# A change to a kernel

A Trainium2 kernel in Tile for eight cores. Each change is traced through the code before it is run; then its result is given, and at the end why.

## The inputs

From the reference program:

~~~python
kernel_name = 'mk_adj_resnorm_d4_adj_r2_f2558d'
~~~

The reference program's inputs, by name, type and shape, before any split over the cores:

~~~text
x: bfloat16 [4096, 128]
adj: bfloat16 [4096, 4096]
L0_gnn_W: bfloat16 [128, 128]
L0_gnn_a: bfloat16 [256, 1]
L1_gnn_gcn_w: bfloat16 [128, 128]
L1_gnn_gcn_b: bfloat16 [128]
L1_gnn_ln_g: bfloat16 [128]
L1_gnn_ln_b: bfloat16 [128]
L1_gnn_w_in: bfloat16 [128, 512]
L1_gnn_conv_w: bfloat16 [256, 4]
L1_gnn_conv_b: bfloat16 [256]
L1_gnn_w_xp: bfloat16 [256, 40]
L1_gnn_w_dt: bfloat16 [8, 256]
L1_gnn_b_dt: bfloat16 [256]
L1_gnn_A_log: bfloat16 [256, 16]
L1_gnn_D_skip: bfloat16 [256]
L1_gnn_w_out: bfloat16 [256, 128]
L2_gnn_W: bfloat16 [128, 128]
L2_gnn_b: bfloat16 [128]
L3_gnn_h0: bfloat16 [4096, 128]
L3_gnn_a: bfloat16 [256, 1]
L3_gnn_temp: bfloat16 [5]
~~~

## The kernel

This version passes the check below. Parts that the changes do not touch are left out, as marked.

~~~python
import concourse.bass as bass
from concourse import mybir
from concourse.masks import make_identity
A = mybir.AluOpType
F = mybir.ActivationFunctionType
AX = mybir.AxisListType
BF = mybir.dt.bfloat16
F32 = mybir.dt.float32
I32 = mybir.dt.int32
GROUPS = [list(range(8))]
SAFE = 18.0
def input_shard_spec():
    return {"L3_gnn_h0": (("core_a", "core_b", "hbm"), None)}
def kernel(tc, ins, outs):
    nc = tc.nc
    out = outs[0]
    x_in, adj = ins["x"], ins["adj"]
    sb = tc.sbuf_pool(name="sb", bufs=1)
    psp = tc.psum_pool(name="psp", bufs=1)
    with sb as sp, psp as pp:
        K = Kern(tc, nc, sp, pp, ins, out)
        K.run()
class Kern:
    def __init__(self, tc, nc, sp, pp, ins, out):
        self.tc, self.nc, self.sp, self.pp, self.ins, self.out = tc, nc, sp, pp, ins, out
    def sb(self, shape, dt=BF, name=None, tag=None, bufs=None):
        kw = {}
        if tag is not None:
            kw["tag"] = tag
        if bufs is not None:
            kw["bufs"] = bufs
        return self.sp.tile(shape, dt, name=name or tag, **kw)
    def ps(self, bank, shape, dt=F32, name=None, bufs=None):
        kw = {} if bufs is None else {"bufs": bufs}
        return self.pp.tile(shape, dt, name=name or bank, tag=bank, **kw)
    def gather(self, dst, src):
        tc = self.tc
        with tc.collective(replica_groups=GROUPS, shared_outs=[dst], sems=1) as cc:
            (s,) = cc.sems
            inc = cc.remote_dma_broadcast_einops(dst, src, remote_sem=s, repeat="R p f -> S p R f")
            cc.wait_inc(s, inc, acquire=[dst])
    def gathers(self, pairs):
        tc = self.tc
        with tc.collective(replica_groups=GROUPS, shared_outs=[d for d, _, _ in pairs], sems=len(pairs)) as cc:
            sems = list(cc.sems)
            incs = [cc.remote_dma_broadcast_einops(v, src, remote_sem=s, **pat) for s, (d, src, (v, pat)) in zip(sems, pairs)]
            for s, inc, (d, _, _) in zip(sems, incs, pairs):
                cc.wait_inc(s, inc, acquire=[d])
    def ag(self, dst, src):
        return (dst, src, (dst, dict(repeat="R p f -> S p R f")))
    def warm(self, bank, n):
        t = self.ps(bank, [128, 512], F32, name="warm")
        for k in range(n):
            self.nc.tensor.matmul(t[:], self.idb[:], self.mask[:, k, :], start=True, stop=True)
    def ln_stats(self, v, h, o=None):
        nc = self.nc
        st = self.sb([128, 2, 6], F32, tag="ln_st", name="ln_st", bufs=2)
        mv = self.sb([128, 2, 2], F32, tag="ln_mv", name="ln_mv", bufs=2)
        o = 2 * h if o is None else o
        for m in range(2):
            nc.vector.bn_stats(st[:, m, :], v[:, o + m, :])
        for m in range(2):
            nc.vector.bn_aggr(mv[:, m, :], st[:, m, :])
        return mv
    def ln_rstd(self, mv):
        nc = self.nc
        rs = self.sb([128, 2], F32, tag="ln_rs", name="ln_rs", bufs=2)
        nc.scalar.activation(rs[:], mv[:, :, 1], F.Ln, bias=self.eps[:])
        nc.scalar.activation(rs[:], rs[:], F.Exp, scale=-0.5)
        return rs
    def ln_shift(self, mv, rs):
        nm = self.sb([128, 2], F32, tag="ln_nm", name="ln_nm", bufs=2)
        self.nc.vector.scalar_tensor_tensor(nm[:], mv[:, :, 0], -1.0, rs[:], A.mult, A.mult)
        return nm
    def prep_rows(self, S1_ps):
        nc = self.nc
        R = self.sb([128, 512], BF, tag="R", name="R")
        nc.scalar.activation(R[:], S1_ps[:], F.Exp, scale=0.8)
        S1 = self.sb([128, 512], F32, tag="hs1", name="S1", bufs=2)
        nc.vector.tensor_copy(S1[:], S1_ps[:])
        self.am = self.sb([128, 3], F32, tag="am", name="am")
        nc.vector.tensor_reduce(self.am[:, 2:3], S1[:], AX.X, A.max, apply_absolute_value=True)
        self.R, self.S1 = R, S1
        self.colv = self.sb([128, 5, 32], F32, tag="colv", name="colv")
    def prep_cols(self, lo, hi, slot):
        nc, cv = self.nc, self.colv
        s2 = cv[:, 0, lo:hi]
        nc.scalar.activation(cv[:, 1, lo:hi], s2, F.Exp)
        nc.scalar.activation(cv[:, 2, lo:hi], s2, F.Exp, scale=0.2)
        nc.vector.tensor_scalar(cv[:, 3, lo:hi], s2, 0.8, None, A.mult)
        nc.vector.tensor_scalar(cv[:, 4, lo:hi], s2, 0.2, None, A.mult)
        nc.vector.tensor_reduce(self.am[:, slot:slot + 1], s2, AX.X, A.max, apply_absolute_value=True)
    def range_flag(self):
        return self.range_test(self.range_max())
    def range_max(self):
        nc = self.nc
        am1 = self.sb([128, 1], F32, tag="am1", name="am1")
        nc.vector.tensor_reduce(am1[:], self.am[:], AX.X, A.max)
        amT = self.ps("b7", [1, 128], F32, name="amT")
        nc.tensor.transpose(amT[:], am1[:], self.idf[:])
        return amT
    def range_test(self, amT):
        nc = self.nc
        amx = self.sb([1, 1], F32, tag="amx", name="amx")
        nc.vector.tensor_reduce(amx[:], amT[:], AX.X, A.max)
        flag = self.sb([1, 1], I32, tag="flag", name="flag")
        nc.vector.tensor_scalar(flag[:], amx[:], SAFE, None, A.is_gt)
        return flag
    def score_act(self, pt, k):
        cv = self.colv
        tmp = self.sb([128, 512], F32, tag="dA2", name="ptmp", bufs=3)
        self.nc.scalar.activation(tmp[:], self.S1[:], F.Relu, bias=cv[:, 3, k:k + 1], scale=0.8)
        self.nc.scalar.activation(pt[:, k, :], tmp[:], F.Exp, bias=cv[:, 4, k:k + 1])
    def score_dve(self, pt, k):
        cv = self.colv
        self.nc.vector.tensor_scalar(pt[:, k, :], self.R[:], cv[:, 1, k:k + 1], cv[:, 2, k:k + 1], A.mult, A.max)
    def score_mask(self, eng, pt, mview, q, lo, hi):
        if hi > lo:
            for a, b, mv in mview(q, lo, hi):
                eng.tensor_tensor(pt[:, 4 * q + a:4 * q + b, :], pt[:, 4 * q + a:4 * q + b, :], mv, A.mult)
    def safe_scores(self, pt, mview, big):
        nc = self.nc
        V = nc.vector
        s2b = lambda q: self.colv[:, 0, 4 * q:4 * q + 4].unsqueeze(2).to_broadcast([128, 4, 512])
        run = self.sb([128, 512], F32, tag="dB", name="fb_run", bufs=3)
# ... lines 126 to 131 left out
            m1 = self.sb([128, 512], F32, tag="dB", name="fb_m", bufs=3)
            V.tensor_reduce(m1[:], t[:].rearrange("p a f -> p f a"), AX.X, A.max)
            V.tensor_tensor(run[:], run[:], m1[:], A.max)
        mx = self.sb([128, 512], F32, tag="dB", name="fb_mx", bufs=3)
# ... lines 136 to 147 left out
    def safe_sums(self, out, pt, rhs, K, gram=None):
        nc = self.nc
        V, T = nc.vector, nc.tensor
# ... lines 151 to 155 left out
        ts = self.sb([128, 512], F32, tag="dB", name="fb_ts", bufs=3)
        V.tensor_copy(ts[:], tT[:])
        ds = self.sb([128, 512], F32, tag="dB", name="fb_ds", bufs=3)
# ... lines 159 to 164 left out
            qs = self.sb([128, 512], F32, tag="dB", name="fb_qs", bufs=3)
# ... lines 166 to 174 left out
    def run(self):
        tc, nc, ins = self.tc, self.nc, self.ins
        sb, ps = self.sb, self.ps
        x_in, adj = ins["x"], ins["adj"]
        nc.scalar.preload_act_table_set("natural_log_exp_and_others")
        V, S, G, T = nc.vector, nc.scalar, nc.gpsimd, nc.tensor
        ET = mybir.EngineType
        with tc.manual_schedule(engines={ET.PE, ET.Activation, ET.DVE, ET.Pool, ET.SP}):
# ... lines 183 to 208 left out
            idb = sb([128, 128], BF, name="idb")
            self.idb = idb
            ones = sb([128, 128], BF, name="ones")
            orow = sb([1, 256], BF, name="orow")
            onesm = sb([128, 128], BF, name="onesm")
            cen = sb([128, 128], BF, name="cen")
            eps = sb([128, 1], F32, name="eps")
            self.eps = eps
            one_c = sb([128, 1], F32, name="one_c")
# ... lines 218 to 220 left out
            w = {}
            def load(name, shape, ap, dt=BF, tag=None):
                t = sb(shape, dt, name="w_" + name, tag=tag)
                with nc.allow_non_contiguous_dma(reason="small"):
                    nc.sync.dma_start(t[:], ap)
                w[name] = t
                return t
# ... lines 228 to 235 left out
            load("gcn_b", [128, 1], col("L1_gnn_gcn_b"))
            load("ln_g", [128, 1], col("L1_gnn_ln_g"))
            load("ln_b", [128, 1], col("L1_gnn_ln_b"))
            load("conv_b", [1, 256], row("L1_gnn_conv_b"))
            load("b_dt", [1, 256], row("L1_gnn_b_dt"))
            load("D", [128, 2], col2("L1_gnn_D_skip"))
            alog = sb([128, 2, 2], BF, name="alog")
# ... lines 243 to 256 left out
            WT = sb([128, 128], name="WT")
# ... lines 258 to 264 left out
            s2_ps = ps("b7", [128, 32], F32, name="s2_ps")
# ... lines 266 to 297 left out
            def l0_sums(ks, ns):
                for k in ks:
                    for n in ns:
                        T.matmul(hp_ps[n // 2][:, n % 2, :], pt[:, k, n * 128:(n + 1) * 128], Wh[:, k, 0:129], start=(k == 0 and n % 2 == 0), stop=(k == 31), skip_group_check=True)
# ... lines 302 to 313 left out
            V.tensor_scalar(xm[:], xl[:], 1.0, None, A.subtract)
            selr = sb([128, 2, 128], name="selr")
            V.tensor_copy(selr[:].rearrange("a h (d n) -> a h d n", n=16), idf[:, 0:16].rearrange("a (h d) -> a h d", h=2).unsqueeze(3).to_broadcast([128, 2, 8, 16]))
            wk = sb([128, 4, 256], name="wk", tag="wk")
            for k in range(4):
                G.tensor_tensor(wk[:, k, :], w["w_in"][:, 0:256], w["conv_w"][:, 0, :, k], A.mult)
            rden = sb([128, 4], F32, tag="rden", name="rden")
            eh = sb([128, 4, 128], F32, tag="f_b", name="eh")
            hr0 = sb([128, 4, 128], F32, tag="f_a", name="hr0")
# ... lines 323 to 333 left out
            def elu(h):
                V.scalar_tensor_tensor(v0[:, sl2[h], :], hr0[:, sl2[h], :], 0.0, xm[:, sl2[h], :], A.max, A.add)
                V.scalar_tensor_tensor(v0[:, sl2[h], :], eh[:, sl2[h], :], 1.0, v0[:, sl2[h], :], A.min, A.add)
            mvs, lns = [None, None], [None, None]
            def ln_apply(v, out, h, rs):
                for m in range(2):
                    V.tensor_scalar(out[:, m, :], v[:, 2 * h + m, :], mvs[h][:, m, 0:1], rs[:, m:m + 1], A.subtract, A.mult)
# ... lines 341 to 355 left out
            Asc = sb([128, 2, 2], F32, name="Asc")
            S.activation(Asc[:], alog[:], F.Exp)
            V.tensor_scalar(Asc[:], Asc[:], -1.0, None, A.mult)
            lng = sb([128, 1], F32, name="lng")
            V.tensor_copy(lng[:], w["ln_g"][:])
            lnb = sb([128, 1], F32, name="lnb")
            V.tensor_copy(lnb[:], w["ln_b"][:])
            gcb = sb([128, 1], F32, name="gcb")
            V.tensor_copy(gcb[:], w["gcn_b"][:])
            Dsk = sb([128, 2], F32, name="Dsk")
            V.tensor_copy(Dsk[:], w["D"][:])
            wBC = sb([128, 2, 2, 8, 16], name="wBC")
            for c in range(2):
                for j in range(2):
                    V.tensor_copy(wBC[:, c, j], w["w_xp"][:, c, 8 + 16 * j:24 + 16 * j].unsqueeze(1).to_broadcast([128, 8, 16]))
            self.warm("b6", 18)
            hm = sb([128, 1], F32, name="hm")
            self.first_core_flag(hm, ones)
            co = sb([128, 5], F32, name="co")
            S.activation(co[:], w["temp"][:], F.Exp, scale=-1.0)
            V.tensor_scalar(co[:], co[:], 1.0, None, A.add)
            V.reciprocal(co[:], co[:])
# ... lines 378 to 394 left out
            def l1_agg(ch, lo, hi):
                for e in range(lo, hi):
                    gh, r_, m = order[e]
                    lw = xg1[:, gh, r_, m * 128:(m + 1) * 128]
                    k = 4 * r_ + 2 * gh + m
                    if ch == 0:
                        T.matmul(ag_ps[0][:], lw, adjX[:, k, 0:272], start=(e == 0), stop=(e == 31))
                    else:
                        T.matmul(ag_ps[1][:], lw, adjT[:, k, 256:512], start=(e == 0), stop=(e == 31))
            hn = sb([128, 520], BF, tag="hn", name="hn")
# ... lines 405 to 407 left out
            NN = (259, 256)
            a1 = two(lambda h: sb([128, 259], BF, tag="h_c", name="a1", bufs=2))
            hr = two(lambda h: sb([128, 259], BF, tag="h_a", name="hr", bufs=2))
            rsd = two(lambda h: sb([128, 259], F32, tag="rsd", name="rsd", bufs=2))
            sg = [sb([128, 2, 256], F32, tag=t, name="sg") for t in ("f_a", "f_c")]
            sp_ = [sb([128, 2, 256], F32, tag=t, name="sp_") for t in ("f_b", "sz")]
            dtu = two(lambda h: sb([128, 2, 2, 256], BF, name="dtu", tag="hC", bufs=2))
            BCs = two(lambda h: sb([128, 2, 256], BF, name="BCs", tag="BCs", bufs=2))
            P = {}
            def st_a1(h):
                S.copy(a1[h][:, 0:NN[h]], ag_ps[0][:, 13:272] if h == 0 else ag_ps[1][:])
            def st_gcn(h):
                P["h", h] = ps("b%d" % (2 + h), [128, 259], F32, name="h_ps")
                T.matmul(P["h", h][:, 0:NN[h]], w["gcn_w"][:], a1[h][:, 0:NN[h]], start=True, stop=True)
            def st_relu(h):
                V.tensor_scalar(hr[h][:, 0:NN[h]], P["h", h][:, 0:NN[h]], gcb[:], 0.0, A.add, A.max)
            def st_cen(h):
                P["c", h] = ps("b%d" % (4 + h), [128, 259], F32, name="hc_ps")
                T.matmul(P["c", h][:, 0:NN[h]], cen[:], hr[h][:, 0:NN[h]], start=True, stop=True)
            def st_sq(h):
                P["q", h] = sb([128, 259], BF, tag="h_c", name="hq", bufs=2)
                S.activation(P["q", h][:, 0:NN[h]], P["c", h][:, 0:NN[h]], F.Square)
            def st_var(h):
                P["v", h] = ps("b%d" % (2 + h), [128, 259], F32, name="var_ps")
                T.matmul(P["v", h][:, 0:NN[h]], onesm[:], P["q", h][:, 0:NN[h]], start=True, stop=True)
            def st_rstd(h):
                S.activation(rsd[h][:, 0:NN[h]], P["v", h][:, 0:NN[h]], F.Ln, bias=eps[:])
                S.activation(rsd[h][:, 0:NN[h]], rsd[h][:, 0:NN[h]], F.Exp, scale=-0.5)
            def st_hn(h):
                hv = hn[:, 259 * h:259 * h + NN[h]]
                V.tensor_tensor(hv, P["c", h][:, 0:NN[h]], rsd[h][:, 0:NN[h]], A.mult)
                V.tensor_scalar(hv, hv, lng[:], lnb[:], A.mult, A.add)
                if h == 0:
                    V.tensor_scalar(hn[:, 0:3], hn[:, 0:3], hm[:], None, A.mult)
            def st_xc(h):
                xc_ps = P["x", h] = ps("b%d" % (6 + h), [128, 2, 256], F32, name="xc_ps")
                for c in range(2):
                    T.matmul(xc_ps[:, c, :], w["conv_b"][:, c * 128:(c + 1) * 128], orow[:, 0:256], start=True, stop=False, skip_group_check=True)
                    for k in range(4):
                        T.matmul(xc_ps[:, c, :], wk[:, k, c * 128:(c + 1) * 128], hn[:, 256 * h + k:256 * h + k + 256], start=False, stop=(k == 3), skip_group_check=True)
            def st_sig(h):
                S.activation(sg[h][:], P["x", h][:], F.Exp, scale=-1.0)
                S.activation(sg[h][:], sg[h][:], F.Ln, bias=one_c[:])
                S.activation(sg[h][:], sg[h][:], F.Exp, scale=-1.0)
            def st_u(h):
                V.tensor_tensor(u[:, h], P["x", h][:], sg[h][:], A.mult)
            def st_dt(h):
                dt_ps = P["d", h] = ps("b%d" % (4 + h), [128, 2, 256], F32, name="dt_ps")
                for co_ in range(2):
                    T.matmul(dt_ps[:, co_, :], w["b_dt"][:, co_ * 128:(co_ + 1) * 128], orow[:, 0:256], start=True, stop=False, skip_group_check=True)
                    for c in range(2):
                        T.matmul(dt_ps[:, co_, :], wdtc[:, c, co_ * 128:(co_ + 1) * 128], u[:, h, c, :], start=False, stop=(c == 1), skip_group_check=True)
            def st_bc(h):
                P["b", h] = ps("b%d" % h, [128, 2, 256], F32, name="BC_ps")
                for j in range(2):
                    for c in range(2):
                        T.matmul(P["b", h][:, j, :], wBC[:, c, j].rearrange("p d n -> p (d n)"), u[:, h, c, :], start=(c == 0), stop=(c == 1))
            def st_bcs(h):
                S.copy(BCs[h][:], P["b", h][:])
            def st_sp(h):
                S.activation(sp_[h][:], P["d", h][:], F.Exp)
                S.activation(sp_[h][:], sp_[h][:], F.Ln, bias=one_c[:])
            def st_dtu(h):
                V.scalar_tensor_tensor(dtu[h][:, :, 0, :], sp_[h][:], 88.0, P["d", h][:], A.min, A.max)
                V.tensor_tensor(dtu[h][:, :, 1, :], dtu[h][:, :, 0, :], u[:, h], A.mult)
            sz = sb([128, 2, 2, 256], BF, name="sz", tag="sz2")
            uds = sb([128, 2, 2, 256], BF, name="uds", tag="uds")
            zz = [sb([128, 2, 256], F32, tag="zz", name="zz") for t in range(2)]
            def st_z(h):
                z_ps = P["z", h] = ps("b%d" % (2 + h), [128, 2, 256], F32, name="z_ps")
                for c in range(2):
                    T.matmul(z_ps[:, c, :], w["w_in"][:, 256 + c * 128:256 + (c + 1) * 128], hn[:, 3 + 256 * h:259 + 256 * h], start=True, stop=True)
            def st_zsig(h):
                S.activation(zz[h][:], P["z", h][:], F.Exp, scale=-1.0)
                S.activation(zz[h][:], zz[h][:], F.Ln, bias=one_c[:])
                S.activation(zz[h][:], zz[h][:], F.Exp, scale=-1.0)
            def st_uds(h):
                V.tensor_tensor(sz[:, h], P["z", h][:], zz[h][:], A.mult)
                for c in range(2):
                    V.tensor_scalar(uds[:, h, c, :], u[:, h, c, :], Dsk[:, c:c + 1], None, A.mult)
                V.tensor_tensor(uds[:, h], uds[:, h], sz[:, h], A.mult)
            dum = lambda n: self.warm("b1", n)
            l1_agg(0, 0, 16)
            wxT_ps = ps("b3", [8, 2, 128], BF, name="wxT_ps")
            for c in range(2):
                T.transpose(wxT_ps[:, c, :], w["w_xp"][:, c, 0:8], idb[:])
            wxT = sb([8, 2, 128], name="wxT")
            V.tensor_copy(wxT[:], wxT_ps[:])
            l1_agg(0, 16, 32)
            wdtc_ps = ps("b4", [128, 2, 256], F32, name="wdtc_ps")
            for c in range(2):
                T.matmul(wdtc_ps[:, c, :], wxT[:, c, :], w["w_dt"][:], start=True, stop=True)
# ... lines 500 to 502 left out
            wdtc = sb([128, 2, 256], name="wdtc")
            S.copy(wdtc[:], wdtc_ps[:])
            ysel = sb([128, 2, 32], name="ysel")
# ... lines 506 to 511 left out
            st_cen(0); st_sq(0)
            l1_agg(1, 16, 23)
            st_var(0); st_rstd(0)
            l1_agg(1, 23, 32)
            st_a1(1); st_hn(0); st_gcn(1); st_relu(1)
            st_xc(0); st_cen(1); st_sq(1); st_sig(0)
            st_var(1); dum(4); st_rstd(1); st_u(0); st_hn(1)
            st_dt(0); st_bc(0); st_sp(0); st_xc(1); st_bcs(0); st_dtu(0)
            st_sig(1); st_z(0); dum(4); st_u(1); st_zsig(0)
            st_dt(1); st_bc(1); st_sp(1); st_bcs(1)
            st_uds(0); st_dtu(1)
            st_z(1); st_zsig(1); st_uds(1)
            a2a = lambda h: (dtr[0:16, h], dtu[h][:].rearrange("p c q t -> p (c q t)"), (dtr[0:16, h].rearrange("a r c q t -> a r (c q t)"), dict(rearrange="R (S a) f -> S a R f")))
            bcg = lambda h, j: self.ag(BCg[j][:, h], BCs[h][:, j, :])
            self.gathers([bcg(0, 0), bcg(0, 1), a2a(0), bcg(1, 0), a2a(1), bcg(1, 1)])
            ysend = sb([64, 8, 512], BF, name="ysend", tag="xg_b")
            units = [(R, c) for R in range(8) for c in range(2)]
            on_pool = (2, 5, 7, 10, 12)
            tl = {}
            g4 = lambda t: t[:].rearrange("p g (h t) -> p g h t", h=2)
            bc = lambda R, j: BCg[j][:, :, R, :].unsqueeze(1).to_broadcast([128, 2, 2, 256])
            def prep(i):
                R, c = units[i]
                ur = sb([128, 2, 512], BF, tag="ur", name="ur", bufs=2)
                dA = sb([128, 2, 512], F32, tag="dA2", name="dA", bufs=3)
                for hh in range(2):
                    ur_ps = ps("b%d" % (2 + 2 * (i % 2) + hh), [128, 512], F32, name="ur_ps")
                    T.matmul(ur_ps[:], selr[:, hh, :], dtr[:, :, R, c, 1, :], start=True, stop=True)
                    S.copy(ur[:, hh, :], ur_ps[:])
                for hh in range(2):
                    dr_ps = ps("b%d" % hh, [128, 512], F32, name="dr_ps")
                    T.matmul(dr_ps[:], selr[:, hh, :], dtr[:, :, R, c, 0, :], start=True, stop=True)
                    S.activation(dA[:, hh, :], dr_ps[:], F.Exp, scale=Asc[:, c, hh:hh + 1])
                dB = sb([128, 2, 512], BF, tag="dB", name="dB", bufs=3)
                (V if i == 0 else G).tensor_tensor(g4(dB), g4(ur), bc(R, 0), A.mult)
                tl[i] = (dA, dB)
            def main(i):
                R, c = units[i]
                dA, dB = tl[i]
                hs = sb([128, 2, 512], BF, tag="hs%d" % c, name="hs", bufs=2)
                for hh in range(2):
                    V.tensor_tensor_scan(hs[:, hh, :], dA[:, hh, :], dB[:, hh, :], 0.0 if R == 0 else tl["h", i - 2][:, hh, 511:512], A.mult, A.add)
                tl["h", i] = hs
            def post(i):
                R, c = units[i]
                if c == 0:
                    tl["y", R] = ps("b6", [64, 512], F32, name="y_ps")
                hC = sb([128, 2, 512], BF, tag="hC", name="hC", bufs=2)
                (G if i in on_pool else V).tensor_tensor(g4(hC), g4(tl["h", i]), bc(R, 1), A.mult)
                tl["c", i] = hC
            def ysum(i):
                R, c = units[i]
                y_ps, hC = tl["y", R], tl["c", i]
                for hh in range(2):
                    T.matmul(y_ps[32 * c:32 * c + 32, :], ysel[:, hh, :], hC[:, hh, :], start=(hh == 0), stop=(hh == 1), skip_group_check=True)
                if c == 1:
                    S.copy(ysend[:, R, :], y_ps[:])
            deg_ps = ps("b7", [128, 4], F32, name="deg")
            prep(0)
            prep(1)
            for i in range(15):
                main(i)
                if i + 2 < 16:
                    prep(i + 2)
                if i < 4:
                    for k in range(32):
                        T.matmul(deg_ps[:, i:i + 1], adjT[:, k, i * 128:(i + 1) * 128], ones[:, 0:1], start=(k == 0), stop=(k == 31))
                post(i)
                if i >= 1:
                    ysum(i - 1)
            dis = sb([128, 4], F32, name="dis")
            S.activation(dis[:], deg_ps[:], F.Ln, bias=one_c[:])
            S.activation(dis[:], dis[:], F.Exp, scale=-0.5)
            dA, dB = tl[15]
            hs = sb([128, 2, 512], BF, tag="hs1", name="hs", bufs=2)
            hC = sb([128, 2, 512], BF, tag="hC", name="hC", bufs=2)
            tl["c", 15] = hC
            for hh in range(2):
                V.tensor_tensor_scan(hs[:, hh, :], dA[:, hh, :], dB[:, hh, :], tl["h", 13][:, hh, 511:512], A.mult, A.add)
                V.tensor_tensor(hC[:, hh, :].rearrange("p (h t) -> p h t", h=2), hs[:, hh, :].rearrange("p (h t) -> p h t", h=2), BCg[1][:, :, 7, :], A.mult)
            ysum(14)
            ysum(15)
            yr = sb([128, 2, 512], BF, name="yr", tag="wk")
            mo_ps = [ps("b%d" % (4 + h), [128, 2, 128], F32, name="mo_ps") for h in range(2)]
            def mo_add(h, src, first, last):
                for m in range(2):
                    for c in range(2):
                        T.matmul(mo_ps[h][:, m, :], src(c)[:, m * 128:(m + 1) * 128], w["w_out"][:, c, :], start=(first and m == 0 and c == 0), stop=(last and c == 1), skip_group_check=True)
            for h in range(2):
                mo_add(h, lambda c: uds[:, h, c, :], True, False)
                for m in range(2):
                    T.matmul(mo_ps[h][:, m, :], idb[:], x1b[h][:, m, :], start=False, stop=False, skip_group_check=True)
                    T.matmul(mo_ps[h][:, m, :], idb[:], x1l[:, 2 * h + m, :], start=False, stop=False, skip_group_check=True)
# ... lines 605 to 637 left out
            def l2_agg(ch, lo, hi):
                for e in range(lo, hi):
                    gh, r_, m = order[e]
                    T.matmul(ag2_ps[ch][:], yg[:, gh, r_, m * 128:(m + 1) * 128], adjT[:, 4 * r_ + 2 * gh + m, ch * 256:(ch + 1) * 256], start=False, stop=(e == 31), skip_group_check=True)
# ... lines 642 to 651 left out
            def l2_out(h):
                for m in range(2):
                    T.matmul(o2_ps[h][:, m, :], a2[h][:, m * 128:(m + 1) * 128], w["W2"][:], start=True, stop=True)
            def l2_ln(h):
                for m in range(2):
                    V.scalar_tensor_tensor(t2[:, 2 * h + m, :], o2_ps[h][:, m, :], dis[:, 2 * h + m:2 * h + m + 1], w["b2"][:], A.mult, A.add)
                V.scalar_tensor_tensor(v2[:, sl2[h], :], t2[:, sl2[h], :], 0.0, x2[:, sl2[h], :], A.max, A.add)
                mvs[h] = self.ln_stats(v2, h)
            def l2_pay(h):
                rs = lns[h] = self.ln_rstd(mvs[h])
                for n in (2 * h, 2 * h + 1):
                    V.scalar_tensor_tensor(xa[:, n, :], v2[:, n, :], 1.0, w["a3b"][:], A.mult, A.mult, accum_out=fr[:, n:n + 1])
                V.scalar_tensor_tensor(fr[:, sl2[h]], mvs[h][:, :, 0], nsa[:], fr[:, sl2[h]], A.mult, A.add)
                V.tensor_tensor(f2[:, sl2[h]], fr[:, sl2[h]], rs[:], A.mult)
                ln_apply(v2, pay[:, h, :, 0:128], h, rs)
                V.tensor_copy(pay[:, h, :, 130], f2[:, sl2[h]])
                V.tensor_tensor(pay[:, h, :, 131], f2[:, sl2[h]], pay[:, h, :, 130], A.subtract)
            R = sb([128, 512], BF, tag="R", name="R")
            S13_ps = ps("b5", [128, 512], F32, name="S13_ps")
            def l3_T(h):
                x3T_ps = ps("b4", [128, 2, 128], BF, name="x3T_ps")
                for m in range(2):
                    T.transpose(x3T_ps[:, m, :], pay[:, h, m, 0:128], idb[:])
                V.tensor_copy(x3T[:, 256 * h:256 * h + 256], x3T_ps[:])
                T.matmul(S13_ps[:, 256 * h:256 * h + 256], a3r[:], x3T[:, 256 * h:256 * h + 256], start=(h == 0), stop=True, skip_group_check=True)
# ... lines 677 to 697 left out
            def mv3(q, lo, hi):
                h, rp = q // 4, q % 4
                res = []
                for a in (0, 2):
                    l, u_ = max(lo, a), min(hi, a + 2)
                    if u_ > l:
                        kb = 4 * (2 * rp + a // 2) + 2 * h
                        res.append((l, u_, mask[:, kb + l - a:kb + u_ - a, :]))
                return res
# ... lines 707 to 709 left out
            def l3_agg(ks, ns):
                for k in ks:
                    for n in ns:
                        T.matmul(ag3[n // 2][:, n % 2, :], pt3[:, k, n * 128:(n + 1) * 128], pgv[:, k // 16, k % 16, 0:129], start=(k == 0 and n % 2 == 0), stop=(k == 31), skip_group_check=True)
            def l3_gram(ks):
                for k in ks:
                    for n in range(4):
                        blk = pt3[:, k, n * 128:(n + 1) * 128]
                        T.matmul(gram[:, n, :], blk, blk, start=(k == 0 and n == 0), stop=(k == 31), skip_group_check=True)
            KS = 26
            def l3_both(lo, hi):
                for k in range(lo, min(hi, KS)):
                    l3_agg((k,), range(4))
                    l3_gram((k,))
# ... lines 724 to 768 left out
            def ft_rd(h):
                V.reciprocal(rd3[:, sl2[h]].unsqueeze(2), ag3[h][:, :, 128:129])
            def ft_rs(h, first):
                V.tensor_tensor(rsn[:, sl2[h]], (sq if first else rsn)[:, sl2[h]], rd3[:, sl2[h]], A.mult)
            def ft_t(h):
                for n in (2 * h, 2 * h + 1):
                    V.scalar_tensor_tensor(fta[:, n, :], ag3[h][:, n % 2, 0:128], rd3[:, n:n + 1], x3c[:, n, :], A.mult, A.add)
            def ft_f(h):
                for n in (2 * h, 2 * h + 1):
                    V.scalar_tensor_tensor(ft[:, n, :], x3[:, n, :], rsn[:, n:n + 1], fta[:, n, :], A.mult, A.add)
            def ft_cl(h):
                V.tensor_scalar(cl[:, sl2[h], :], ft[:, sl2[h], :], -1e-6, 1e-6, A.max, A.min)
            def ft_b(h):
                V.tensor_tensor(ftb[h][:], ft[:, sl2[h], :], cl[:, sl2[h], :], A.subtract)
# ... lines 783 to 804 left out
            def pu(h, ks):
                for k in ks:
                    for m in range(2):
                        T.matmul(pu_ps[h][:, m, :], pt3[:, k, 2 * h + m::4], fg[:, k // 16, (k % 16) // 2, (k % 2) * 128:(k % 2 + 1) * 128], start=(k == 0 and m == 0), stop=(k == 31), skip_group_check=True)
# ... lines 809 to 829 left out
            for h in range(2):
                nc.sync.dma_start(self.out[:, :].rearrange("(r p n) f -> p r n f", n=4, p=128)[:, :, 2 * h:2 * h + 2, :].rearrange("p r n f -> p r (n f)"), og[:, h])
    def first_core_flag(self, hm, ones):
        nc = self.nc
        z = self.sb([128, 8], F32, name="hmrow")
        nc.vector.memset(z[:], 1.0)
        nc.vector.memset(z[:, 0:1], 0.0)
        vp = nc.vector.partition_id()
        nc.vector.tensor_copy(hm[:], z[:, bass.ds(vp, 1)])
~~~

## The check

Each version is built for the chip and then run in the instruction-level simulator with its race detector on. The run must end, and the outputs must be finite and agree with the reference within bounds. A version can fail by a data race, a semaphore race, a deadlock, NaN or inf, wrong values, a read of memory that it has not written, or a refusal by the build. The simulator fills memory that was never written with NaN and refuses most reads of bytes that still belong to an earlier tile. Tile gives a tile its slot at its first write; tiles of one tag take their slots in the order in which the code first writes them, while other ready work may be reordered; a deadlock over slots is found when the kernel is built.

## Change 1, to the kernel above

~~~diff
--- before.py
+++ after.py
@@ -209,7 +209,10 @@
             idb = sb([128, 128], BF, name="idb")
             self.idb = idb
             ones = sb([128, 128], BF, name="ones")
-            orow = sb([1, 256], BF, name="orow")
+            orow = sb([5, 256], BF, name="orow")
+            tri = sb([5, 3], F32, name="tri")
+            V.memset(tri[:], 1.0)
+            G.affine_select(out=tri[:], in_=tri[:], compare_op=A.is_ge, fill=0.0, base=-3, pattern=[[1, 3]], channel_multiplier=1)
             onesm = sb([128, 128], BF, name="onesm")
             cen = sb([128, 128], BF, name="cen")
             eps = sb([128, 1], F32, name="eps")
@@ -236,7 +239,11 @@
             load("gcn_b", [128, 1], col("L1_gnn_gcn_b"))
             load("ln_g", [128, 1], col("L1_gnn_ln_g"))
             load("ln_b", [128, 1], col("L1_gnn_ln_b"))
-            load("conv_b", [1, 256], row("L1_gnn_conv_b"))
+            cb5 = sb([5, 256], BF, name="cb5")
+            cwT = sb([4, 256], BF, name="cwT")
+            with nc.allow_non_contiguous_dma(reason="small"):
+                nc.sync.dma_start(cb5[4:5, :], row("L1_gnn_conv_b"))
+                nc.sync.dma_start(cwT[:], ins["L1_gnn_conv_w"][:, :].rearrange("d k -> k d"))
             load("b_dt", [1, 256], row("L1_gnn_b_dt"))
             load("D", [128, 2], col2("L1_gnn_D_skip"))
             alog = sb([128, 2, 2], BF, name="alog")
@@ -314,9 +321,13 @@
             V.tensor_scalar(xm[:], xl[:], 1.0, None, A.subtract)
             selr = sb([128, 2, 128], name="selr")
             V.tensor_copy(selr[:].rearrange("a h (d n) -> a h d n", n=16), idf[:, 0:16].rearrange("a (h d) -> a h d", h=2).unsqueeze(3).to_broadcast([128, 2, 8, 16]))
+            lng = sb([128, 1], F32, name="lng")
+            V.tensor_copy(lng[:], w["ln_g"][:])
+            wig = sb([128, 512], BF, name="wig")
+            S.activation(wig[:], w["w_in"][:], F.Copy, scale=lng[:])
             wk = sb([128, 4, 256], name="wk", tag="wk")
             for k in range(4):
-                G.tensor_tensor(wk[:, k, :], w["w_in"][:, 0:256], w["conv_w"][:, 0, :, k], A.mult)
+                G.tensor_tensor(wk[:, k, :], wig[:, 0:256], w["conv_w"][:, 0, :, k], A.mult)
             rden = sb([128, 4], F32, tag="rden", name="rden")
             eh = sb([128, 4, 128], F32, tag="f_b", name="eh")
             hr0 = sb([128, 4, 128], F32, tag="f_a", name="hr0")
@@ -356,10 +367,8 @@
             Asc = sb([128, 2, 2], F32, name="Asc")
             S.activation(Asc[:], alog[:], F.Exp)
             V.tensor_scalar(Asc[:], Asc[:], -1.0, None, A.mult)
-            lng = sb([128, 1], F32, name="lng")
-            V.tensor_copy(lng[:], w["ln_g"][:])
-            lnb = sb([128, 1], F32, name="lnb")
-            V.tensor_copy(lnb[:], w["ln_b"][:])
+            lb4 = sb([128, 4], BF, name="lb4")
+            V.tensor_copy(lb4[:], w["ln_b"][:].to_broadcast([128, 4]))
             gcb = sb([128, 1], F32, name="gcb")
             V.tensor_copy(gcb[:], w["gcn_b"][:])
             Dsk = sb([128, 2], F32, name="Dsk")
@@ -371,6 +380,9 @@
             self.warm("b6", 18)
             hm = sb([128, 1], F32, name="hm")
             self.first_core_flag(hm, ones)
+            ind0 = sb([5, 256], BF, name="ind0")
+            V.memset(ind0[:], 1.0)
+            V.tensor_scalar(ind0[:, 0:3], tri[:], hm[0:5, :], None, A.max)
             co = sb([128, 5], F32, name="co")
             S.activation(co[:], w["temp"][:], F.Exp, scale=-1.0)
             V.tensor_scalar(co[:], co[:], 1.0, None, A.add)
@@ -436,34 +448,40 @@
             def st_hn(h):
                 hv = hn[:, 259 * h:259 * h + NN[h]]
                 V.tensor_tensor(hv, P["c", h][:, 0:NN[h]], rsd[h][:, 0:NN[h]], A.mult)
-                V.tensor_scalar(hv, hv, lng[:], lnb[:], A.mult, A.add)
                 if h == 0:
                     V.tensor_scalar(hn[:, 0:3], hn[:, 0:3], hm[:], None, A.mult)
-            def st_xc(h):
+            def st_xb(h):
                 xc_ps = P["x", h] = ps("b%d" % (6 + h), [128, 2, 256], F32, name="xc_ps")
                 for c in range(2):
-                    T.matmul(xc_ps[:, c, :], w["conv_b"][:, c * 128:(c + 1) * 128], orow[:, 0:256], start=True, stop=False, skip_group_check=True)
-                    for k in range(4):
-                        T.matmul(xc_ps[:, c, :], wk[:, k, c * 128:(c + 1) * 128], hn[:, 256 * h + k:256 * h + k + 256], start=False, stop=(k == 3), skip_group_check=True)
-            def st_sig(h):
-                S.activation(sg[h][:], P["x", h][:], F.Exp, scale=-1.0)
-                S.activation(sg[h][:], sg[h][:], F.Ln, bias=one_c[:])
-                S.activation(sg[h][:], sg[h][:], F.Exp, scale=-1.0)
+                    T.matmul(xc_ps[:, c, :], cb5[:, c * 128:(c + 1) * 128], (ind0, orow)[h][:, 0:256], start=(c == 0), stop=False, skip_group_check=True)
+            def st_xc(h, c):
+                for k in range(4):
+                    T.matmul(P["x", h][:, c, :], wk[:, k, c * 128:(c + 1) * 128], hn[:, 256 * h + k:256 * h + k + 256], start=False, stop=(k == 3), skip_group_check=True)
+            def st_sig(h, *st):
+                for k in st:
+                    if k == 0:
+                        S.activation(sg[h][:], P["x", h][:], F.Exp, scale=-1.0)
+                    elif k == 1:
+                        S.activation(sg[h][:], sg[h][:], F.Ln, bias=one_c[:])
+                    else:
+                        S.activation(sg[h][:], sg[h][:], F.Exp, scale=-1.0)
             def st_u(h):
                 V.tensor_tensor(u[:, h], P["x", h][:], sg[h][:], A.mult)
+            def st_db(h):
+                P["d", h] = ps("b%d" % (4 + h), [128, 2, 256], F32, name="dt_ps")
+                for co_ in range(2):
+                    T.matmul(P["d", h][:, co_, :], w["b_dt"][:, co_ * 128:(co_ + 1) * 128], orow[0:1, 0:256], start=(co_ == 0), stop=False, skip_group_check=True)
             def st_dt(h):
-                dt_ps = P["d", h] = ps("b%d" % (4 + h), [128, 2, 256], F32, name="dt_ps")
                 for co_ in range(2):
-                    T.matmul(dt_ps[:, co_, :], w["b_dt"][:, co_ * 128:(co_ + 1) * 128], orow[:, 0:256], start=True, stop=False, skip_group_check=True)
                     for c in range(2):
-                        T.matmul(dt_ps[:, co_, :], wdtc[:, c, co_ * 128:(co_ + 1) * 128], u[:, h, c, :], start=False, stop=(c == 1), skip_group_check=True)
+                        T.matmul(P["d", h][:, co_, :], wdtc[:, c, co_ * 128:(co_ + 1) * 128], u[:, h, c, :], start=False, stop=(c == 1), skip_group_check=True)
             def st_bc(h):
                 P["b", h] = ps("b%d" % h, [128, 2, 256], F32, name="BC_ps")
                 for j in range(2):
                     for c in range(2):
                         T.matmul(P["b", h][:, j, :], wBC[:, c, j].rearrange("p d n -> p (d n)"), u[:, h, c, :], start=(c == 0), stop=(c == 1))
             def st_bcs(h):
-                S.copy(BCs[h][:], P["b", h][:])
+                V.tensor_copy(BCs[h][:], P["b", h][:])
             def st_sp(h):
                 S.activation(sp_[h][:], P["d", h][:], F.Exp)
                 S.activation(sp_[h][:], sp_[h][:], F.Ln, bias=one_c[:])
@@ -476,16 +494,22 @@
             def st_z(h):
                 z_ps = P["z", h] = ps("b%d" % (2 + h), [128, 2, 256], F32, name="z_ps")
                 for c in range(2):
-                    T.matmul(z_ps[:, c, :], w["w_in"][:, 256 + c * 128:256 + (c + 1) * 128], hn[:, 3 + 256 * h:259 + 256 * h], start=True, stop=True)
-            def st_zsig(h):
-                S.activation(zz[h][:], P["z", h][:], F.Exp, scale=-1.0)
-                S.activation(zz[h][:], zz[h][:], F.Ln, bias=one_c[:])
-                S.activation(zz[h][:], zz[h][:], F.Exp, scale=-1.0)
-            def st_uds(h):
+                    T.matmul(z_ps[:, c, :], zb[:, c * 128:(c + 1) * 128], orow[0:1, 0:256], start=(c == 0), stop=False, skip_group_check=True)
+                    T.matmul(z_ps[:, c, :], wig[:, 256 + c * 128:256 + (c + 1) * 128], hn[:, 3 + 256 * h:259 + 256 * h], start=False, stop=True, skip_group_check=True)
+            def st_zsig(h, *st):
+                for k in st:
+                    if k == 0:
+                        S.activation(zz[h][:], P["z", h][:], F.Exp, scale=-1.0)
+                    elif k == 1:
+                        S.activation(zz[h][:], zz[h][:], F.Ln, bias=one_c[:])
+                    else:
+                        S.activation(zz[h][:], zz[h][:], F.Exp, scale=-1.0)
+            def st_sz(h):
                 V.tensor_tensor(sz[:, h], P["z", h][:], zz[h][:], A.mult)
+            def st_uds(h, e):
                 for c in range(2):
-                    V.tensor_scalar(uds[:, h, c, :], u[:, h, c, :], Dsk[:, c:c + 1], None, A.mult)
-                V.tensor_tensor(uds[:, h], uds[:, h], sz[:, h], A.mult)
+                    e.tensor_scalar(uds[:, h, c, :], u[:, h, c, :], Dsk[:, c:c + 1], None, A.mult)
+                e.tensor_tensor(uds[:, h], uds[:, h], sz[:, h], A.mult)
             dum = lambda n: self.warm("b1", n)
             l1_agg(0, 0, 16)
             wxT_ps = ps("b3", [8, 2, 128], BF, name="wxT_ps")
@@ -493,6 +517,11 @@
                 T.transpose(wxT_ps[:, c, :], w["w_xp"][:, c, 0:8], idb[:])
             wxT = sb([8, 2, 128], name="wxT")
             V.tensor_copy(wxT[:], wxT_ps[:])
+            bw_ps = ps("b6", [4, 512], F32, name="bw_ps")
+            T.matmul(bw_ps[:], lb4[:], w["w_in"][:], start=True, stop=True)
+            V.tensor_tensor(cb5[0:4, :], cwT[:], bw_ps[:, 0:256], A.mult)
+            zb = sb([1, 256], BF, name="zb")
+            V.tensor_copy(zb[:], bw_ps[0:1, 256:512])
             l1_agg(0, 16, 32)
             wdtc_ps = ps("b4", [128, 2, 256], F32, name="wdtc_ps")
             for c in range(2):
@@ -512,85 +541,99 @@
             st_cen(0); st_sq(0)
             l1_agg(1, 16, 23)
             st_var(0); st_rstd(0)
+            st_xb(0)
             l1_agg(1, 23, 32)
-            st_a1(1); st_hn(0); st_gcn(1); st_relu(1)
-            st_xc(0); st_cen(1); st_sq(1); st_sig(0)
-            st_var(1); dum(4); st_rstd(1); st_u(0); st_hn(1)
-            st_dt(0); st_bc(0); st_sp(0); st_xc(1); st_bcs(0); st_dtu(0)
-            st_sig(1); st_z(0); dum(4); st_u(1); st_zsig(0)
-            st_dt(1); st_bc(1); st_sp(1); st_bcs(1)
-            st_uds(0); st_dtu(1)
-            st_z(1); st_zsig(1); st_uds(1)
+            st_a1(1); st_hn(0); st_xb(1); st_gcn(1); st_relu(1)
+            st_db(0); st_xc(0, 0); st_cen(1); st_sq(1); st_xc(0, 1)
+            st_sig(0, 0); st_var(1); st_rstd(1); st_sig(0, 1, 2); st_hn(1)
+            st_z(0); dum(3); st_u(0)
+            st_zsig(0, 0)
+            st_xc(1, 0); st_xc(1, 1); st_sig(1, 0); st_db(1)
+            st_dt(0); st_bc(0); st_bcs(0)
+            st_sig(1, 1, 2); st_u(1); st_sp(0); st_dtu(0)
+            st_dt(1); st_bc(1); st_bcs(1); st_zsig(0, 1)
+            st_sp(1); st_dtu(1)
+            st_zsig(0, 2); st_z(1); st_sz(0); st_uds(0, V)
             a2a = lambda h: (dtr[0:16, h], dtu[h][:].rearrange("p c q t -> p (c q t)"), (dtr[0:16, h].rearrange("a r c q t -> a r (c q t)"), dict(rearrange="R (S a) f -> S a R f")))
             bcg = lambda h, j: self.ag(BCg[j][:, h], BCs[h][:, j, :])
-            self.gathers([bcg(0, 0), bcg(0, 1), a2a(0), bcg(1, 0), a2a(1), bcg(1, 1)])
+            self.gathers([bcg(0, 0), a2a(0), bcg(1, 0), a2a(1), bcg(0, 1), bcg(1, 1)])
             ysend = sb([64, 8, 512], BF, name="ysend", tag="xg_b")
-            units = [(R, c) for R in range(8) for c in range(2)]
-            on_pool = (2, 5, 7, 10, 12)
-            tl = {}
-            g4 = lambda t: t[:].rearrange("p g (h t) -> p g h t", h=2)
-            bc = lambda R, j: BCg[j][:, :, R, :].unsqueeze(1).to_broadcast([128, 2, 2, 256])
+            units = [(0, c, h) for h in range(2) for c in range(2)] + [(R, c, None) for R in range(1, 8) for c in range(2)]
+            NU = len(units)
+            on_pool = ((1, 0), (2, 1), (3, 1), (5, 0), (6, 0))
+            tl, last = {}, [None, None]
+            hv4 = lambda t, h: t[:].rearrange("p g (h t) -> p g h t", h=(2 if h is None else 1))
+            hsel = lambda h: slice(0, 2) if h is None else slice(h, h + 1)
+            bc = lambda R, j, h: BCg[j][:, hsel(h), R, :].unsqueeze(1).to_broadcast([128, 2, 2 if h is None else 1, 256])
+            NT = lambda h: 512 if h is None else 256
             def prep(i):
-                R, c = units[i]
-                ur = sb([128, 2, 512], BF, tag="ur", name="ur", bufs=2)
-                dA = sb([128, 2, 512], F32, tag="dA2", name="dA", bufs=3)
+                R, c, h = units[i]
+                ur = sb([128, 2, NT(h)], BF, tag="ur", name="ur", bufs=2)
+                dA = sb([128, 2, NT(h)], F32, tag="dA2", name="dA", bufs=3)
                 for hh in range(2):
-                    ur_ps = ps("b%d" % (2 + 2 * (i % 2) + hh), [128, 512], F32, name="ur_ps")
-                    T.matmul(ur_ps[:], selr[:, hh, :], dtr[:, :, R, c, 1, :], start=True, stop=True)
+                    ur_ps = ps("b%d" % (4 - 2 * (i % 2) + hh), [128, NT(h)], F32, name="ur_ps")
+                    T.matmul(ur_ps[:], selr[:, hh, :], dtr[:, hsel(h), R, c, 1, :], start=True, stop=True)
                     S.copy(ur[:, hh, :], ur_ps[:])
                 for hh in range(2):
-                    dr_ps = ps("b%d" % hh, [128, 512], F32, name="dr_ps")
-                    T.matmul(dr_ps[:], selr[:, hh, :], dtr[:, :, R, c, 0, :], start=True, stop=True)
+                    dr_ps = ps("b%d" % hh, [128, NT(h)], F32, name="dr_ps")
+                    T.matmul(dr_ps[:], selr[:, hh, :], dtr[:, hsel(h), R, c, 0, :], start=True, stop=True)
                     S.activation(dA[:, hh, :], dr_ps[:], F.Exp, scale=Asc[:, c, hh:hh + 1])
-                dB = sb([128, 2, 512], BF, tag="dB", name="dB", bufs=3)
-                (V if i == 0 else G).tensor_tensor(g4(dB), g4(ur), bc(R, 0), A.mult)
+                dB = sb([128, 2, NT(h)], BF, tag="dB", name="dB", bufs=3)
+                (V if i < 2 else G).tensor_tensor(hv4(dB, h), hv4(ur, h), bc(R, 0, h), A.mult)
                 tl[i] = (dA, dB)
             def main(i):
-                R, c = units[i]
+                R, c, h = units[i]
                 dA, dB = tl[i]
-                hs = sb([128, 2, 512], BF, tag="hs%d" % c, name="hs", bufs=2)
+                hs = sb([128, 2, NT(h)], BF, tag="hs%d" % c, name="hs", bufs=2)
                 for hh in range(2):
-                    V.tensor_tensor_scan(hs[:, hh, :], dA[:, hh, :], dB[:, hh, :], 0.0 if R == 0 else tl["h", i - 2][:, hh, 511:512], A.mult, A.add)
+                    V.tensor_tensor_scan(hs[:, hh, :], dA[:, hh, :], dB[:, hh, :], 0.0 if last[c] is None else last[c][:, hh], A.mult, A.add)
+                last[c] = hs[:, :, NT(h) - 1:NT(h)]
                 tl["h", i] = hs
             def post(i):
-                R, c = units[i]
-                if c == 0:
+                R, c, h = units[i]
+                if c == 0 and not h:
                     tl["y", R] = ps("b6", [64, 512], F32, name="y_ps")
-                hC = sb([128, 2, 512], BF, tag="hC", name="hC", bufs=2)
-                (G if i in on_pool else V).tensor_tensor(g4(hC), g4(tl["h", i]), bc(R, 1), A.mult)
+                hC = sb([128, 2, NT(h)], BF, tag="hC", name="hC", bufs=2)
+                (G if (R, c) in on_pool or h == 0 else V).tensor_tensor(hv4(hC, h), hv4(tl["h", i], h), bc(R, 1, h), A.mult)
                 tl["c", i] = hC
             def ysum(i):
-                R, c = units[i]
+                R, c, h = units[i]
                 y_ps, hC = tl["y", R], tl["c", i]
+                o = 256 * (h or 0)
                 for hh in range(2):
-                    T.matmul(y_ps[32 * c:32 * c + 32, :], ysel[:, hh, :], hC[:, hh, :], start=(hh == 0), stop=(hh == 1), skip_group_check=True)
-                if c == 1:
+                    T.matmul(y_ps[32 * c:32 * c + 32, o:o + NT(h)], ysel[:, hh, :], hC[:, hh, :], start=(hh == 0), stop=(hh == 1), skip_group_check=True)
+                if c == 1 and h != 0:
                     S.copy(ysend[:, R, :], y_ps[:])
             deg_ps = ps("b7", [128, 4], F32, name="deg")
             prep(0)
             prep(1)
-            for i in range(15):
+            st_zsig(1, 0, 1, 2)
+            for i in range(NU - 1):
                 main(i)
-                if i + 2 < 16:
+                if i + 2 < NU:
                     prep(i + 2)
-                if i < 4:
+                if i == 1:
+                    st_sz(1)
+                    st_uds(1, G)
+                if 4 <= i < 8:
+                    n = i - 4
                     for k in range(32):
-                        T.matmul(deg_ps[:, i:i + 1], adjT[:, k, i * 128:(i + 1) * 128], ones[:, 0:1], start=(k == 0), stop=(k == 31))
+                        T.matmul(deg_ps[:, n:n + 1], adjT[:, k, n * 128:(n + 1) * 128], ones[:, 0:1], start=(k == 0), stop=(k == 31))
                 post(i)
                 if i >= 1:
                     ysum(i - 1)
             dis = sb([128, 4], F32, name="dis")
             S.activation(dis[:], deg_ps[:], F.Ln, bias=one_c[:])
             S.activation(dis[:], dis[:], F.Exp, scale=-0.5)
-            dA, dB = tl[15]
+            dA, dB = tl[NU - 1]
             hs = sb([128, 2, 512], BF, tag="hs1", name="hs", bufs=2)
             hC = sb([128, 2, 512], BF, tag="hC", name="hC", bufs=2)
-            tl["c", 15] = hC
+            tl["c", NU - 1] = hC
             for hh in range(2):
-                V.tensor_tensor_scan(hs[:, hh, :], dA[:, hh, :], dB[:, hh, :], tl["h", 13][:, hh, 511:512], A.mult, A.add)
+                V.tensor_tensor_scan(hs[:, hh, :], dA[:, hh, :], dB[:, hh, :], last[1][:, hh], A.mult, A.add)
                 V.tensor_tensor(hC[:, hh, :].rearrange("p (h t) -> p h t", h=2), hs[:, hh, :].rearrange("p (h t) -> p h t", h=2), BCg[1][:, :, 7, :], A.mult)
-            ysum(14)
-            ysum(15)
+            ysum(NU - 2)
+            ysum(NU - 1)
             yr = sb([128, 2, 512], BF, name="yr", tag="wk")
             mo_ps = [ps("b%d" % (4 + h), [128, 2, 128], F32, name="mo_ps") for h in range(2)]
             def mo_add(h, src, first, last):
~~~

### Trace

1. The hunks in order.
- `orow` grows from `[1,256]` to `[5,256]`; a new F32 `tri [5,3]` is filled by V and then by G.
- The `conv_b` load becomes `cb5[4:5]`; `cwT [4,256]` is loaded transposed.
- `lng` moves earlier; `wig = w_in * lng` on ACT; `wk` is built from `wig`.
- `lnb` becomes `lb4 [128,4]` BF.
- `ind0 [5,256]` is built from `tri` and `hm`.
- `st_hn` loses its affine line. `st_xc` splits into `st_xb` (bias, b6/b7) and `st_xc(h, c)`. `st_sig` is staged, `st_db` is split from `st_dt` (b4/b5), and `st_bcs` moves to V.
- `st_z` (b2/b3) gains a bias matmul from `zb`; `st_zsig` is staged; `st_sz` is split from `st_uds`, which takes an engine.
- `bw_ps` on b6 feeds `cb5[0:4]` and `zb`.
- The call order and the gather order change.
- The scan units at R=0 split by half, giving 18 units. The `ur_ps` banks become `4 - 2 * (i % 2) + hh`. `st_zsig(1, ...)` moves after `prep(1)`, and `st_sz(1)`, `st_uds(1, G)` move to loop trip 1.

2. Bias algebra. `tri` keeps 1.0 where p + j - 3 >= 0. Row 0 gives 0,0,0; row 1 gives 0,0,1; row 2 gives 0,1,1; row 3 gives 1,1,1; row 4 gives 1,1,1. Tap k at column t reads token t+k-3, which on the first core is padding when t+k < 3, so the mask fits. `hm` is 0 on that core and 1 elsewhere, and `A.max` with `hm[0:5, :]` gives all ones elsewhere. `bw_ps` rows are each ln_b times w_in; `cb5[0:4]` multiplies row k by `cwT[k]`, and row 4 is the conv bias. The product with five contraction rows is the lost `lnb` term plus the bias. Values agree.

3. New operands. `bw_ps [4,512]` F32 is 2048 bytes, one bank. V reads one PSUM input and one SBUF input for `cb5[0:4]`. `tri` is SBUF, so G may touch it. `st_uds(1, G)` touches `uds`, `u`, `Dsk`, `sz`, all SBUF. `wig` uses a per-partition scale on ACT, which the ScalarE page of the Trainium skill gives as a normal operand. `st_db` and `st_z` take `orow[0:1, ...]` against one-row `b_dt` and `zb`. The fill of `orow` is left out, so whether it covers all five rows is not shown.

4. Is the accumulation group sound with `start=(c == 0)`? On `xc_ps`, c=0 clears the whole bank's bits and writes columns 0–255; c=1 with start False finds clear bits at columns 256–511 and overwrites. The later taps add on set bits. The PSUM page of the Trainium skill states exactly this idiom. `dt_ps` and `z_ps` follow the same form, and each bank holds one tile, so nothing clears it midway.

5. Banks in the front section. `st_db(0)` takes b4 from `hc_ps(0)`, whose readers `st_sq(0)` and `st_hn(0)` precede it in the code. `st_db(1)` takes b5 after `st_hn(1)`. `st_z(0)` takes b2 after `st_rstd(0)`; `st_z(1)` takes b3 after `st_rstd(1)`. `st_xb(0)` takes b6 after the two V reads of `bw_ps`. In each case the waiting matmul follows the releasing reads, and those reads need only earlier PE work. No cycle appears here.

6. The shared `zz` tag. Both `zz` tiles use one tag with the pool's `bufs=1`. `zz[0]` is last read in `st_sz(0)`, printed before the gathers; `zz[1]` is first written in `st_zsig(1, 0, 1, 2)`, later. The handover is in order.

7. Who still reads `z_ps` for h=1 when the scan begins? `st_z(1)` writes `"b%d" % (2 + h)`, which is b3. Its readers are `S.activation(zz[h][:], P["z", h][:], F.Exp, scale=-1.0)` in stage 0 of `st_zsig(1, 0, 1, 2)`, and `V.tensor_tensor(sz[:, h], P["z", h][:], zz[h][:], A.mult)` in `st_sz(1)`. The first stands after `prep(1)`; the second stands in the loop under `if i == 1`, after `main(1)` and `prep(3)`.

8. Which banks do the preps take before those reads? For `prep(0)`, 4 - 0 + hh gives b4 and b5, whose `dt_ps` readers (`st_sp`, `st_dtu`) are all done in order. For `prep(1)`, 4 - 2 + hh gives b2 and b3. Bank b2 held `z_ps(0)`, last read by `st_sz(0)`, so it is free. Bank b3 holds `z_ps(1)`, still owed both reads of step 7. `ps` passes no `bufs`, and `psp` is opened with `bufs=1`, so tag b3 has a single slot.

9. Can that wait be met? The matmul `T.matmul(ur_ps[:], selr[:, hh, :], ...)` of `prep(1)`, hh=1, is the first write of the new b3 tile and needs the slot. The slot is released only after ACT's `st_zsig(1, 0)` and V's `st_sz(1)`. On ACT, `prep(1)` issues `S.copy(ur[:, 1, :], ur_ps[:])` ahead of `st_zsig(1, 0)`, and the copy needs that same matmul. The PSUM page describes the ScalarE queue as strict FIFO, and the block is a `manual_schedule` naming ACT, PE and DVE, so nothing lets the activation pass the copy. The ring is: matmul on b3 waits for the release, the release waits for `st_zsig(1, 0)`, that waits behind the copy, and the copy waits for the matmul.

10. Does V form a second ring? `st_sz(1)` follows `main(1)` on V, and `main(1)` needs `dB` of unit 1, multiplied from `ur`, which holds the blocked copy. So even if the activation were ahead, V would still hold b3. `prep(3)` also wants b2 and b3 before `st_sz(1)`. The earlier version had `st_zsig(1); st_uds(1)` before the gathers, so b3 was free when the preps began; that order was removed here.

11. Remaining scan code. `tl["y", 0]` is made at unit 0 only, since `not h` is false for unit 2 and its halves write columns 0–255 and 256–511. `last[c]` reads column 255 after units 0 to 3, then 511. The loop covers i=0..16, and `NU - 1` = 17 is the tail with c=1, matching tag `hs1`. `deg` columns 0..3 are written at i=4..7. These close.

12. Forecast. The circular wait on b3 is independent of timing: one slot, a first write in `prep(1)`, and two reads of the old tile placed behind work that depends on that write. It should be found as the kernel is built. The unseen fill of `orow` and the Copy with a per-partition scale are lesser doubts.

Verdict before the run: it deadlocks (chance of passing: 4 in 100).

### Result

The version deadlocked.

~~~text
concourse.bass_interp.DeadlockException: Deadlock detected!
Tile ur_ps_1071 (needed by I-1072, InstMatmult from kernel.py::575) is waiting for a slot of tag 'b3' of pool 'psp' (bufs=1); all of that tag's slots are held by z_ps_1025.
If the tiles on a line above must be live at the same time, raise bufs= for their tag or give some of them another tag.
Core 0, ins I-1073, InstTensorCopy from kernel.py::576 deadlocked waiting for instruction I-1072, InstMatmult from kernel.py::575 to complete in instruction I-1073
Core 0, ins I-1075, InstMatmult from kernel.py::579 deadlocked waiting for instruction I-1072, InstMatmult from kernel.py::575 to start in instruction I-1075
Core 0, ins I-1076, InstActivation from kernel.py::580 deadlocked waiting for instruction I-1075, InstMatmult from kernel.py::579 to complete in instruction I-1076
Core 0, ins I-1076, InstActivation from kernel.py::580 deadlocked waiting for instruction I-1073, InstTensorCopy from kernel.py::576 to start in instruction I-1076
Core 0, ins I-1078, InstMatmult from kernel.py::579 deadlocked waiting for instruction I-1075, InstMatmult from kernel.py::579 to start in instruction I-1078
Core 0, ins I-1079, InstActivation from kernel.py::580 deadlocked waiting for instruction I-1078, InstMatmult from kernel.py::579 to complete in instruction I-1079
Core 0, ins I-1079, InstActivation from kernel.py::580 deadlocked waiting for instruction I-1076, InstActivation from kernel.py::580 to start in instruction I-1079
Core 0, ins I-1081, InstTensorTensor from kernel.py::582 deadlocked waiting for instruction I-1073, InstTensorCopy from kernel.py::576 to complete in instruction I-1081
Core 0, ins I-1082, InstActivation from kernel.py::502 deadlocked waiting for instruction I-1079, InstActivation from kernel.py::580 to start in instruction I-1082
Core 0, ins I-1083, InstActivation from kernel.py::504 deadlocked waiting for ins
~~~

## Trying a fix

Steps 7 to 9 found this. I-1072, line 575, is `prep(1)`'s matmul into b3, held by `z_ps_1025`; I-1073 is its copy, I-1082 the `st_zsig` activation behind it. The repair moves `z_ps(1)` to b7, idle from `st_u(1)` to `deg_ps`, keeping the deferral.

~~~diff
--- before.py
+++ after.py
@@ -493,5 +493,5 @@
             zz = [sb([128, 2, 256], F32, tag="zz", name="zz") for t in range(2)]
             def st_z(h):
-                z_ps = P["z", h] = ps("b%d" % (2 + h), [128, 2, 256], F32, name="z_ps")
+                z_ps = P["z", h] = ps("b%d" % (2 + 5 * h), [128, 2, 256], F32, name="z_ps")
                 for c in range(2):
                     T.matmul(z_ps[:, c, :], zb[:, c * 128:(c + 1) * 128], orow[0:1, 0:256], start=(c == 0), stop=False, skip_group_check=True)
~~~

With h=1 the bank is b7. `st_z(1)` then waits only for `st_sig(1, 0)` and `st_u(1)`, both earlier, and `deg_ps` is first written at i=4, after `st_sz(1)` at i=1. Bank b3 is free after `st_rstd(1)`. PSUM stays at eight banks. The left-out tag of `u`, now read by `st_uds(1, G)` inside the loop, and values never reached before are the remaining risks. Chance of passing: 83 in 100.

The patched version passed the check.

The run confirms that bank b7 closes the cycle and that the left-out tag of `u` does no harm in the check; the patched version was not run on a chip. The patch cures the fault and gives up no part of the change. "`st_z(1)` then waits only for" two reads is true of the slot alone: its matmuls also need `zb`, `wig` and `hn`. No other printed place needs mending.

## Why change 1 failed

A tag with one slot passes to its next tile only after the last read of the tile that holds it, so no such read may stand behind work that needs the next tile. The one slot is in the code and the message; release after the last reader is how Tile works. Before the change `prep(0)` took b3, but `st_z(1); st_zsig(1); st_uds(1)` all stood before the gathers, so both reads were done.

On a chip. The build stops while the instructions are being ordered, so no program exists and nothing reaches a chip.

The trace in hindsight. Steps 7 to 9 decided it and hold. Step 10's second ring is borne out as far as V's stalled `dB` product; the printed part of the message reaches no `st_sz(1)` instruction.

The doubts of steps 3 and 12 are settled by the patched version's pass. A row of `orow` that was never written would have failed the check in `st_xb(1)` as a read of memory not written, and a wrong `F.Copy` with a per-partition scale would have spoiled `wig`; the run ended, and the outputs were finite and within bounds. The failing version could not show this, as it stopped before it ran.

To carry over. When a change moves the readers of a tile in a single-slot tag later, list every tile first written to that tag in between, working out computed tag names, such as the banks here, for each trip. Then check whether a moved reader is queued behind work that depends on such a write.
